# A change to a kernel

A Trainium2 kernel in raw Bass. Each change is traced through the code before it is run; then its result is given, and at the end why.

## The kernel

This version passes the check below. Parts that the changes do not touch are left out, as marked.

~~~python
import itertools
from contextlib import ExitStack
import concourse.bass as bass
from concourse import mybir
F32 = mybir.dt.float32
F32R = mybir.dt.float32r
ACT = mybir.ActivationFunctionType
ALU = mybir.AluOpType
AX_X = mybir.AxisListType.X
P = 128
LN_EPS = 1e-5
RMS_EPS = 1e-6
LOWEST = -3.0e38
def wait_from(eng, sem, count):
    if not isinstance(count, int) or count > 0:
        eng.wait_ge(sem, count)
def waits_here(eng, passed):
    eng.sem_inc(passed, 1)
def bounds(total, size):
    return [(i, min(i + size, total)) for i in range(0, total, size)]
class Memory:
    def __init__(self, nc, ctx, stage):
        self.nc, self.ctx, self.stage = nc, ctx, stage
    def sbuf(self, name, shape, dtype=F32):
        return self.ctx.enter_context(self.nc.sbuf_tensor(f"{self.stage}_{name}", shape, dtype))
    def psum(self, name, shape, dtype=F32):
        return self.ctx.enter_context(self.nc.psum_tensor(f"{self.stage}_{name}", shape, dtype))
    def sem(self, name):
        return self.ctx.enter_context(self.nc.semaphore(f"{self.stage}_{name}"))
def query_stage(nc, d):
    B, S, D = d["x"].shape
    T = B * S
    NT = T // P
    GT = min(512, T)
    NG = T // GT
    GB = GT // S
    C = D // P
    NH = d["Wq"].shape[1] // P
    HQ = 4
    BAT = NH // HQ
    PAIRS = NH * S // P
    TPG = GT // P
    RING = 4
    LAG = 3
    with ExitStack() as ctx:
# ... lines 46 to 102 left out
        XB = NG * C
# ... lines 104 to 111 left out
            def group(g):
                for k in range(BAT):
                    sp.wait_ge(qw_ready, g * NH + (k + 1) * HQ)
                    waits_here(sp, passed)
                    sp.dma_start(
                        d["qT"][bass.ds(g * GB, GB), :, k * HQ:(k + 1) * HQ, :].rearrange("b p h s -> p b (h s)"),
                        qw[:, k % 2].rearrange("p b h s -> p b (h s)")).then_inc(qw_stored[k % 2], 16)
# ... lines 119 to 144 left out
        def _(dve):
            def normalize(g):
                dve.wait_ge(rstd_ready, g + 1)
                for t in range(g * TPG, (g + 1) * TPG):
                    dve.tensor_scalar(xn[:, t], x_sb[:, t], mv[:, t, 0:1], rstd[:, t:t + 1],
                                      ALU.subtract, ALU.mult).then_inc(xn_ready, 1)
            for g in range(NG):
                dve.wait_ge(x_loaded[g], 16)
# ... lines 153 to 165 left out
            for c in range(C):
                dve.wait_ge(w_split_hi, c + 1)
                dve.tensor_tensor(w_lo[:, c], w_raw[:, c], w_hi[:, c], ALU.subtract).then_inc(w_split_lo, 1)
            for n in range(XB):
                g, c = n // C, n % C
                dve.wait_ge(hi_ready, n + 1)
                dve.tensor_tensor(xT_lo[:, c, g * GT:(g + 1) * GT], tp[n % 2][:],
                                  xT_hi[:, c, g * GT:(g + 1) * GT], ALU.subtract).then_inc(lo_ready, 1)
            dve.wait_ge(wqk_ready, 1)
            dve.wait_ge(const_ready, 5)
            dve.tensor_copy(select[:], head_ones[:]).then_inc(const_ready, 1)
            def mean_squares(g):
                dve.wait_ge(sq_summed, g * NH + NH)
                wait_from(dve, sq_turned, g)
                dve.tensor_scalar(mean_sq[:], ssq[:].rearrange("h (b s) -> h b s", s=S).unsqueeze(2).broadcast_to(
                    [NH, GB, 2, S]), 1.0 / P, RMS_EPS, ALU.mult, ALU.add).then_inc(mean_sq_ready, 1)
            def to_rows(g):
                dve.wait_ge(sq_turned, g + 1)
                for i in range(2):
                    rows = slice(i * S, (i + 1) * S)
                    dve.tensor_copy(msq[rows, bass.ds(g * GB, GB)], turned_sq[rows, :, i::2]).then_inc(msq_ready, 1)
# ... lines 187 to 217 left out
            def group(g, first):
                for h in range(NH):
                    act.wait_ge(q_ready, g * NH + (h + 1))
                    wait_from(act, sq_lo_ready, g * NH + (h - RING + 1))
                    act.activation(sq[:, h % RING], qp[h % RING][:], ACT.Square).then_inc(sq_ready, 1)
                    act.wait_ge(sq_ready, g * NH + (h + 1))
                    wait_from(act, sq_summed, g * NH + (h - RING + 1))
                    act.activation(sq_hi[:, h % RING], sq[:, h % RING], ACT.Copy).then_inc(sq_hi_ready, 1)
# ... lines 226 to 244 left out
            def sum_squares(g, h):
                pe.wait_ge(sq_lo_ready, g * NH + (h + 1))
                if h == 0:
                    wait_from(pe, mean_sq_ready, g)
                for n, part in enumerate((sq_hi, sq_lo)):
                    last = pe.matmul(ssq[:], select[:, h], part[:, h % RING], start=h == 0 and n == 0,
                                     stop=h == NH - 1 and n == 1, skip_group_check=True)
                last.then_inc(sq_summed, 1)
            def turn_squares(g):
                pe.wait_ge(mean_sq_ready, g + 1)
                wait_from(pe, msq_ready, g * 2)
                waits_here(pe, passed)
                for b in range(GB):
                    last = pe.transpose(turned_sq[:, b], mean_sq[:, b].rearrange("h a s -> h (a s)"),
                                        ident[:NH, :NH])
                last.then_inc(sq_turned, 1)
# ... lines 261 to 284 left out
def attention_stage(nc, d):
    B, S, D = d["x"].shape
    KEYS = d["keys"]
    C = D // P
    KH = d["Wk"].shape[1] // P
    NH = d["Wq"].shape[1] // P
    QPK = NH // KH
    ROWS = QPK * S
    QT = ROWS // P
    PAIRS = NH * S // P
    PADDED = d["ctxT"].shape[3]
    TILES = bounds(PADDED, P)
    NT = len(TILES)
    SLOTS = [list(range(i, min(i + 2, NT))) for i in range(0, NT, 2)]
    NS = len(SLOTS)
    GROUPS = [list(range(i, min(i + 4, NT))) for i in range(0, NT, 4)]
    NGR = len(GROUPS)
    NC = 4
    piece = (PADDED // NC) // 2 * 2
    ends = [PADDED - piece * (NC - 1 - i) for i in range(NC)]
    CHUNKS = list(zip([0] + ends[:-1], ends))
    NSC = QT * NC
    SCORES = {0: [(0, 0), (1, 0)], 1: [(0, 1), (1, 1)], 2: [(0, 2), (0, 3)], 3: [(1, 2), (1, 3)]}
    COMPLETE = {2: 0, 3: 1}
    HALVES = bounds(KEYS, KEYS // 2 + 1)
    EXPS = {3: (0, 0), 4: (1, 0), 5: (0, 1), 6: (1, 1)}
    NE = len(EXPS)
    TURNED = {0: (0, 1), 1: (0, 2), 2: (0, 3), 5: (1, 0)}
    ORDER = [c for s in sorted(SCORES) for c in SCORES[s]]
    assert NS == 7 and NGR == 4 and QT == 2 and KH == 4
    def at(b, h, off, per, more):
        return b * (KH * per) + ((h + off) * per + more)
    def moved(b, h, off):
        return b * (KH // 2 * 16) + ((h + off) // 2 * 16 + 16)
    with ExitStack() as ctx:
# ... lines 320 to 412 left out
        def j_bank(b, h, j):
            return ((h + 1) % 2 * NS + j) % 2
        def turned(b, h, j):
            off, i = (-1, j + 1) if j + 1 < NS else (0, 0)
            return off, i, ((h + off) % 2 * NS + i) % 2
        def s_bank(h, n):
            return s_ps[n % 2]
        def keys_of(tile):
            return min(TILES[tile][1], KEYS) - TILES[tile][0]
        def width(tiles):
            return TILES[tiles[-1]][1] - TILES[tiles[0]][0]
        def queries_after(b, h, scores, split):
            if scores and h == 0 and not (isinstance(b, int) and b == 0):
                split(b, KH - 1)
            if scores and h > 0 and not (isinstance(b, int) and b == B - 1):
                split(b + 1, h - 1)
        @block.sync
        def _(sp):
# ... lines 431 to 435 left out
            WEIGHTS = 16 * (2 * C + 1)
            def load_context(b):
                wait_from(sp, c_hi_ready, b * NS)
                wait_from(sp, c_lo_ready, b * NS)
                waits_here(sp, passed)
                sp.dma_start(c_raw[:], d["ctxT"][bass.ds(b, 1)].rearrange("a c p k -> (a p) c k")
                             ).then_inc(c_loaded, 16)
            def load_queries(b):
                wait_from(sp, q_lo_ready, b * KH)
                waits_here(sp, passed)
                sp.dma_start(q_raw[:].rearrange("p h r -> p (h r)"),
                             d["qT"][bass.ds(b, 1)].rearrange("a p h s -> (a p) (h s)")).then_inc(q_loaded, 16)
# ... lines 448 to 469 left out
            def store_output(b, h):
                hh = (h - 1) % KH
                bb = b if h > 0 else b - 1
                sp.wait_ge(o_ready, at(b, h, -1, 1, 1))
                waits_here(sp, passed)
                sp.dma_start(d["oT"][bass.ds(bb, 1), :, hh * QPK:(hh + 1) * QPK, :].rearrange(
                    "a p h s -> (a p) (h s)"), oT[:, hh % 2]).then_inc(o_stored[hh % 2], 16)
# ... lines 477 to 480 left out
        def _(pool):
# ... lines 482 to 508 left out
            def split_queries(b, h):
                pool.wait_ge(q_hi_ready, at(b, h, 0, 1, 1))
                pool.tensor_tensor(q_lo[:, h], q_raw[:, h], q_hi[:, h], ALU.subtract).then_inc(q_lo_ready, 1)
            def step(b, h, scores, values, project):
                if isinstance(b, int) and b < 0:
                    for hh in range(KH):
                        split_queries(0, hh)
                for j in range(NS):
                    if project:
                        if j in (2, 4, 6):
                            norms(b, h, (j - 2) // 2)
                if project:
                    norms(b, h, 3)
                queries_after(b, h, scores, split_queries)
            pipeline(pool, step)
        @block.scalar
        def _(act):
# ... lines 526 to 529 left out
            def split_context(b, j):
                a, z = TILES[SLOTS[j][0]][0], TILES[SLOTS[j][-1]][1]
                act.wait_ge(c_loaded, b * 16 + 16)
                wait_from(act, kv_ready, at(b, 0, -1, NS, NS + j + 1) - NS)
                act.activation(c_hi[:, :, a:z], c_raw[:, :, a:z], ACT.Copy).then_inc(c_hi_ready, 1)
            def split_queries(b, h):
                act.wait_ge(q_loaded, b * 16 + 16)
                wait_from(act, s_ready, at(b, h, -KH + 1, NSC, 0))
                act.activation(q_hi[:, h], q_raw[:, h], ACT.Copy).then_inc(q_hi_ready, 1)
            def exponentials(b, h, q, half):
                a, z = HALVES[half]
                act.wait_ge(shift_ready, at(b, h, 0, QT, q + 1))
                act.activation(probs[:, h % 2, q, a:z], probs[:, h % 2, q, a:z], ACT.Exp, bias=shift[:, q:q + 1],
                               scale=rqb[:, h * QT + q:h * QT + q + 1],
                               accum_out=den_parts[:, h % 2, q, half:half + 1]).then_inc(exp_ready, 1)
            def step(b, h, scores, values, project):
# ... lines 546 to 551 left out
                for j in range(NS):
# ... lines 553 to 560 left out
                    if scores and j in EXPS:
                        exponentials(b, h, *EXPS[j])
                    if j in TURNED and (scores if TURNED[j][0] == 0 else project):
                        off, g = TURNED[j]
                        w = width(GROUPS[g])
# ... lines 566 to 570 left out
                    if project:
# ... lines 572 to 579 left out
                        act.activation(k_raw[:rows, sl], kv_ps[j_bank(b, h, j)][:rows, 0:n, 0:P], ACT.Copy
                                       ).then_inc(k_copied, 1)
                    if project and h == KH - 2 and not (isinstance(b, int) and b == B - 1) and not first:
                        split_context(b + 1, j)
                queries_after(b, h, scores, split_queries)
            pipeline(act, step)
        @block.vector
        def _(dve):
            for c in range(C):
                dve.wait_ge(w_hi_ready, c + 1)
                dve.tensor_tensor(w_lo[:, c], w_raw[:, c].rearrange("p h n e -> p h (n e)"), w_hi[:, c],
                                  ALU.subtract).then_inc(w_lo_ready, 1)
            dve.wait_ge(w_loaded, 16 * (2 * C + 1))
            def split_context(b, j):
                a, z = TILES[SLOTS[j][0]][0], TILES[SLOTS[j][-1]][1]
                dve.wait_ge(c_hi_ready, b * NS + (j + 1))
                dve.tensor_tensor(c_lo[:, :, a:z], c_raw[:, :, a:z], c_hi[:, :, a:z], ALU.subtract
                                  ).then_inc(c_lo_ready, 1)
            def sum_squares(b, h, off, g):
                tiles = GROUPS[g]
                n, rows = len(tiles), width(tiles[:1])
                sl = slice(tiles[0], tiles[-1] + 1)
                dve.wait_ge(k_squared, at(b, h, off, NGR, g + 1))
                wait_from(dve, k_mean, at(b, h, off - 1, NGR, g + 1))
                dve.tensor_reduce(k_ss[:rows, sl], k_sq[:rows, 0:n], AX_X, ALU.add).then_inc(k_summed, 1)
            def denominators(b, h):
                par = (h - 1) % 2
                dve.wait_ge(exp_ready, at(b, h, -1, NE, NE))
                dve.tensor_tensor(den[:, par], den_parts[:, par, :, 0], den_parts[:, par, :, 1],
                                  ALU.add).then_inc(den_ready, 1)
                dve.wait_ge(den_ready, at(b, h, -1, 1, 1))
                wait_from(dve, rden_stored, at(b, h, -1, 16, -16))
                dve.reciprocal(rden[:, par], den[:, par]).then_inc(rden_ready, 1)
            def output(b, h):
                par = (h - 1) % 2
                dve.wait_ge(pv_done, at(b, h, -1, NS, NS))
                dve.wait_ge(rden_b_ready[par], moved(b, h, -1))
                wait_from(dve, o_stored[par], moved(b, h, -3))
                dve.tensor_tensor(oT[:, par], o_ps[:], rden_b[:, par], ALU.mult).then_inc(o_ready, 1)
            def copy_scores(b, h, q, c):
                n = ORDER.index((q, c))
                a, z = CHUNKS[c]
                z = min(z, KEYS)
                dve.wait_ge(s_ready, at(b, h, 0, NSC, n + 1))
                if n == 0:
                    wait_from(dve, pT_ready, at(b, h, -1, NS, 0))
                    wait_from(dve, max_ready, at(b, h, 0, QT, 0))
                dve.tensor_scalar(probs[:, h % 2, q, a:z], s_bank(h, n)[:, 0:z - a], 1.0, LOWEST,
                                  ALU.mult, ALU.max, accum_out=piece_max[:, q, c:c + 1]
                                  ).then_inc(s_copied, 1)
            def step(b, h, scores, values, project):
# ... lines 631 to 634 left out
                for j in range(NS):
                    if scores and j == 0 and h == 0:
                        wait_from(dve, exp_ready, at(b, 0, 0, NE, 0))
                        dve.tensor_copy(rqb[:], rq[:, bass.ds(b * PAIRS, PAIRS)]).then_inc(rqb_ready, 1)
                    if scores if j == NS - 1 else values:
                        off, i, bank = turned(b, h, j)
                        n = len(SLOTS[i])
                        rows = keys_of(SLOTS[i][0])
                        dve.wait_ge(pT_hi_ready, at(b, h, off, NS, i + 1))
                        dve.tensor_tensor(pT[:rows, bank, 0:n, 1], pT_ps[bank][:rows, 0:n], pT[:rows, bank, 0:n, 0],
                                          ALU.subtract).then_inc(pT_lo_ready, 1)
                    if values and j == NS - 1:
                        output(b, h)
                    if scores and j in SCORES:
                        copy_scores(b, h, *SCORES[j][0])
                    if j in TURNED and (scores if TURNED[j][0] == 0 else project):
                        off, g = TURNED[j]
                        w = width(GROUPS[g])
# ... lines 653 to 655 left out
                        dve.tensor_tensor(kT_lo[:, par, a:a + w], kT_ps[:, 0:w], kT_hi[:, par, a:a + w],
                                          ALU.subtract).then_inc(kT_lo_ready, 1)
                    if project:
                        n = len(SLOTS[j])
# ... lines 660 to 662 left out
                        dve.tensor_tensor(v_lo[:rows, (h + 1) % 2, sl], kv_ps[j_bank(b, h, j)][:rows, 0:n, P:2 * P],
                                          v_hi[:rows, (h + 1) % 2, sl], ALU.subtract).then_inc(v_lo_ready, 1)
                    if scores and j in SCORES:
                        copy_scores(b, h, *SCORES[j][1])
                    if scores and j in COMPLETE:
# ... lines 668 to 673 left out
                        dve.tensor_scalar(shift[:, q:q + 1], row_max[:, q:q + 1],
                                          rqb[:, h * QT + q:h * QT + q + 1], -1.0, ALU.mult, ALU.mult
                                          ).then_inc(shift_ready, 1)
                    if project and h == KH - 2 and not (isinstance(b, int) and b == B - 1) and not first:
                        split_context(b + 1, j)
                    if values and j == 0:
# ... lines 680 to 686 left out
        def _(pe):
# ... lines 688 to 704 left out
            def score_piece(b, h, q, c):
                n = ORDER.index((q, c))
                a, z = CHUNKS[c]
                groups = 1 + max(t for t in range(NT) if TILES[t][0] < z) // 4
                pe.wait_ge(kT_lo_ready, at(b, h, 0, NGR, groups))
                pe.wait_ge(q_lo_ready, at(b, h, 0, 1, 1))
                wait_from(pe, s_copied, at(b, h, 0, NSC, n - 1))
                for i, (x, y) in enumerate(((q_hi, kT_hi), (q_hi, kT_lo), (q_lo, kT_hi))):
                    last = pe.matmul(s_bank(h, n)[:, 0:z - a], x[:, h, q * P:(q + 1) * P], y[:, h % 2, a:z],
                                     start=i == 0, stop=i == 2)
                last.then_inc(s_ready, 1)
            def turn_keys(b, h, off, g):
                pe.wait_ge(k_unit_ready, at(b, h, off, NGR, g + 1))
                wait_from(pe, kT_lo_ready, at(b, h, off, NGR, g))
                for i, t in enumerate(GROUPS[g]):
                    a, z = TILES[t]
                    last = pe.transpose(kT_ps[:, i * P:i * P + z - a], k_unit[:z - a, g % 2, i], ident[:z - a, :z - a])
                last.then_inc(kT_ready, 1)
            def turn_probs(b, h, j):
                off, slot, bank = turned(b, h, j)
                behind = TILES[SLOTS[slot][-1]][1] > HALVES[0][1]
                pe.wait_ge(exp_ready, at(b, h, off, NE, NE if behind else NE // 2))
                wait_from(pe, pT_lo_ready, at(b, h, off, NS, slot - 1))
                par = (h + off) % 2
# ... lines 729 to 748 left out
            def step(b, h, scores, values, project):
                for j in range(NS):
                    if scores if j == NS - 1 else values:
                        turn_probs(b, h, j)
                    if scores and j in SCORES:
                        score_piece(b, h, *SCORES[j][0])
                    if j in TURNED and (scores if TURNED[j][0] == 0 else project):
                        turn_keys(b, h, *TURNED[j])
                    if values:
                        add_values(b, h, j)
                    if project:
                        project_slot(b, h, j)
                    if scores and j in SCORES:
                        score_piece(b, h, *SCORES[j][1])
            pipeline(pe, step)
def recurrent_stage(nc, d):
    B, S, D = d["x"].shape
    T = B * S
    C = D // P
    NH = d["Wo"].shape[0] // P
    GT = min(512, T)
    GB = GT // S
    NG = T // GT
    NT = GT // P
    BT = P // S
    E = d["experts"]
    TOP = d["top"]
    CAP = d["capacity"]
    SLOTS = E * CAP
    N_IN = 6
    with ExitStack() as ctx:
        m = Memory(nc, ctx, "rec")
        wo_hi = m.sbuf("wo_hi", [P, NH, D], F32R)
        wo_lo = m.sbuf("wo_lo", [P, NH, D], F32R)
        w_in_hi = m.sbuf("w_in_hi", [P, N_IN, C, D], F32R)
        w_in_lo = m.sbuf("w_in_lo", [P, N_IN, C, D], F32R)
        w_ro = m.sbuf("w_ro", [P, C, D])
        w_down = m.sbuf("w_down", [P, C, D])
        init = m.sbuf("init", [P, C])
        router = m.sbuf("router", [P, C, E])
# ... lines 789 to 809 left out
        before = m.sbuf("before", [P, P])
# ... lines 811 to 832 left out
        in_ps = [m.psum(f"in{i}", [P, GT]) for i in range(3)]
        t_ps = m.psum("t", [P, GT])
        l_ps = m.psum("l", [P, NT, E])
        n_ps = m.psum("n", [P, NT, E])
        wo_loaded = m.sem("wo_loaded")
        w_loaded = m.sem("w_loaded")
        consts = m.sem("consts")
        tables_set = m.sem("tables_set")
        o_loaded = [m.sem(f"o_loaded{i}") for i in range(2)]
        x_loaded = m.sem("x_loaded")
        wo_hi_ready = m.sem("wo_hi_ready")
        wo_lo_ready = m.sem("wo_lo_ready")
        w_hi_ready = m.sem("w_hi_ready")
        w_lo_ready = m.sem("w_lo_ready")
        o_hi_ready = m.sem("o_hi_ready")
        o_lo_ready = m.sem("o_lo_ready")
        xT_lo_ready = m.sem("xT_lo_ready")
        y_ready = m.sem("y_ready")
        x1_ready = m.sem("x1_ready")
        norm_step = m.sem("norm_step")
        scan_step = m.sem("scan_step")
        route_step = m.sem("route_step")
        place_step = m.sem("place_step")
        var_ready = m.sem("var_ready")
        rstd_ready = m.sem("rstd_ready")
        xn_ready = m.sem("xn_ready")
        turned = m.sem("turned")
        xT_ready = m.sem("xT_ready")
        in_ready = m.sem("in_ready")
        act_in = m.sem("act_in")
        read_by_dve = m.sem("read_by_dve")
# ... lines 864 to 880 left out
        W_F, W_I, W_V, W_GATE, W_UP, W_Q = range(N_IN)
        FILLS = ([(w, c) for c in range(C) for w in (W_F, W_I, W_V)]
                 + [(w, c) for c in range(C) for w in (W_GATE, W_UP)] + [(W_Q, c) for c in range(C)])
        NF = len(FILLS)
        BY_ACT = [n for n, (w, _) in enumerate(FILLS) if w in (W_F, W_I, W_V, W_GATE)]
        BY_DVE = [n for n, (w, _) in enumerate(FILLS) if w in (W_V, W_GATE, W_UP)]
        def groups(eng, body):
            body(0, NG > 1)
            if NG > 2:
                with eng.Fori(1, NG - 1) as g:
                    body(g, True)
            if NG > 1:
                body(NG - 1, False)
        @block.sync
        def _(sp):
            def load_x(g):
                wait_from(sp, x1_ready, g * NT)
                waits_here(sp, passed)
                sp.dma_start(x[:], d["x"][bass.ds(g * GB, GB)].rearrange("b s d -> (b s) d").rearrange(
                    "(n p) d -> p n d", p=P)).then_inc(x_loaded, 16)
            def load_output(g, t):
                wait_from(sp, o_lo_ready, g * NT + (t - 1))
                waits_here(sp, passed)
                for b in range(BT):
                    sp.dma_start(oT[:, t % 2, :, b], d["oT"][bass.ds(g * GB + t * BT + b, 1)].rearrange(
                        "a p h s -> (a p) h s")).then_inc(o_loaded[t % 2], 16)
            def body(g, more):
                if more:
                    load_x(g + 1)
                    for t in range(NT):
                        load_output(g + 1, t)
                sp.wait_ge(x2_ready, g * NT + NT)
                waits_here(sp, passed)
                sp.dma_start(d["sum0"][bass.ds(g * GT, GT)].rearrange("(n p) d -> p n d", p=P), x2[:]
                             ).then_inc(x2_stored, 16)
                sp.wait_ge(xn_ready, g * (2 * NT) + 2 * NT)
                waits_here(sp, passed)
# ... lines 918 to 945 left out
        def _(pool):
# ... lines 947 to 955 left out
            pool.affine_select(out=before[:], in_=before[:], compare_op=ALU.is_gt, fill=0.0, base=0,
                               pattern=[[1, P]], channel_multiplier=-1).then_inc(consts, 1)
            pool.iota(empty[:, :, 1], [[0, E]], base=T, channel_multiplier=1,
                      allow_small_or_imprecise_dtypes=True).then_inc(consts, 1)
            pool.iota(slot_base[:], [[-1, E]], base=SLOTS, channel_multiplier=0,
                      allow_small_or_imprecise_dtypes=True).then_inc(consts, 1)
            pool.iota(token[:], [[P, NT]], base=0, channel_multiplier=1,
                      allow_small_or_imprecise_dtypes=True).then_inc(consts, 1)
            def deviation(g, k):
                pool.wait_ge(var_ready, g * 2 + (k + 1))
                pool.tensor_tensor(rstd[:], var[:], neg_half[:], ALU.pow).then_inc(rstd_ready, 1)
            def split_output(g, t):
                pool.wait_ge(o_hi_ready, g * NT + (t + 1))
                wait_from(pool, y_ready, g * NT + (t - 1))
                pool.tensor_tensor(oT_lo[:, t % 2], oT[:, t % 2].rearrange("p h b s -> p h (b s)"), oT_hi[:, t % 2],
                                   ALU.subtract).then_inc(o_lo_ready, 1)
            def send(g, tiles):
                for t in tiles:
                    pool.wait_ge(pair_ready, g * NT + (t + 1))
                    waits_here(pool, passed)
                    for k in range(TOP):
                        pool.indirect_dma_start(
                            out=d["slots"], out_offset=bass.IndirectOffsetOnAxis(ap=place[:, t, k:k + 1], axis=0),
                            in_=pair[:, t, k], in_offset=None, bounds_check=SLOTS - 1, oob_is_err=False
                        ).then_inc(scattered, 16)
            def body(g, more):
                if more:
                    for t in range(NT // 2):
                        split_output(g + 1, t)
                if not isinstance(g, int) or g > 0:
                    send(g - 1, range(NT // 2))
                deviation(g, 1)
                if not isinstance(g, int) or g > 0:
                    send(g - 1, range(NT // 2, NT))
                if more:
                    deviation(g + 1, 0)
            for t in range(NT // 2):
                split_output(0, t)
            deviation(0, 0)
            pool.wait_ge(tables_set, 16 * (4 + NG))
# ... lines 996 to 999 left out
        def _(act):
            def split_output(g, t):
                act.wait_ge(o_loaded[t % 2], g * (NT // 2 * BT * 16) + BT * 16 * (t // 2 + 1))
                wait_from(act, y_ready, g * NT + (t - 1))
                act.activation(oT_hi[:, t % 2], oT[:, t % 2].rearrange("p h b s -> p h (b s)"), ACT.Copy
                               ).then_inc(o_hi_ready, 1)
            def body(g, more):
                for c in range(C):
                    act.wait_ge(turned, g * (2 * C) + (c + 1))
                    wait_from(act, in_ready, g * NF)
                    act.activation(xT_hi[:, c], t_ps[:], ACT.Copy).then_inc(xT_ready, 1)
                for n in BY_ACT:
                    if more and n in (BY_ACT[0], BY_ACT[3]):
                        split_output(g + 1, BY_ACT.index(n) // 3)
                    w, c = FILLS[n]
                    act.wait_ge(in_ready, g * NF + (n + 1))
                    out = {W_F: f, W_I: g_, W_V: sv, W_GATE: sv}[w]
                    if w == W_GATE:
                        act.wait_ge(gated, g * C + (c + 1))
                    act.activation(out[:, c], in_ps[n % 3][:], ACT.Tanh if w == W_F else ACT.Sigmoid
                                   ).then_inc(act_in, 1)
                for c in range(C):
                    act.wait_ge(z_ready, g * C + (c + 1))
                    act.activation(sz[:, c], z[:, c], ACT.Sigmoid).then_inc(sz_ready, 1)
                if more:
                    split_output(g + 1, 2)
                    split_output(g + 1, 3)
                for c in range(C):
                    act.wait_ge(turned, g * (2 * C) + (C + c + 1))
# ... lines 1029 to 1035 left out
            for t in range(2):
                split_output(0, t)
            act.wait_ge(w_loaded, 16 * 10)
            act.activation(w_in_hi[:], w_in, ACT.Copy).then_inc(w_hi_ready, 1)
            for t in range(2, NT):
                split_output(0, t)
            act.wait_ge(w_lo_ready, 1)
            groups(act, body)
        @block.vector
        def _(dve):
            def add_output(g, t):
                dve.wait_ge(x_loaded, g * 16 + 16)
                dve.wait_ge(y_ready, g * NT + (t + 1))
                dve.tensor_tensor(x1[:, t], y_ps[t % 2][:, 0:D], x[:, t], ALU.add).then_inc(x1_ready, 1)
            def split_output(g, t):
                dve.wait_ge(o_hi_ready, g * NT + (t + 1))
                wait_from(dve, y_ready, g * NT + (t - 1))
                dve.tensor_tensor(oT_lo[:, t % 2], oT[:, t % 2].rearrange("p h b s -> p h (b s)"), oT_hi[:, t % 2],
                                  ALU.subtract).then_inc(o_lo_ready, 1)
            def linked(step, base):
                counts = itertools.count(1)
                def link(*instructions):
                    for ins in instructions:
                        count = next(counts)
                        ins.then_inc(step, 1)
                    dve.wait_ge(step, base + count)
                    waits_here(dve, passed)
                return link
            def norm(g, k):
                src, ready = ((x1, x1_ready), (x2, x2_ready))[k]
                dve.wait_ge(ready, g * NT + NT)
                link = linked(norm_step, g * (4 * NT) + k * (2 * NT))
                link(*[dve.bn_stats(stats[:, t], src[:, t]) for t in range(NT)])
                link(*[dve.bn_aggr(mv[:, t], stats[:, t]) for t in range(NT)])
                dve.tensor_scalar(var[:], mv[:, :, 1], LN_EPS, None, ALU.add).then_inc(var_ready, 1)
                dve.wait_ge(rstd_ready, g * 2 + (k + 1))
                if k == 0:
                    wait_from(dve, xn_stored, g * 16)
                    wait_from(dve, turned, g * (2 * C))
                else:
                    dve.wait_ge(turned, g * (2 * C) + C)
                for t in range(NT):
                    dve.tensor_scalar(xn[:, t], src[:, t], mv[:, t, 0:1], rstd[:, t:t + 1],
                                      ALU.subtract, ALU.mult).then_inc(xn_ready, 1)
            def encode_places(g):
                link = linked(place_step, g * PLACE_STEPS)
                dve.wait_ge(counted, g * NT + NT)
                link(dve.scalar_tensor_tensor(out=tmp[:], in0=n_ps[:], scalar=float(-E),
                                              in1=slot_base[:].unsqueeze(1).broadcast_to([P, NT, E]),
                                              op0=ALU.mult, op1=ALU.add),
                     dve.scalar_tensor_tensor(out=kept[:], in0=n_ps[:], scalar=float(CAP), in1=chosen[:],
                                              op0=ALU.is_lt, op1=ALU.mult))
                link(dve.tensor_tensor(code[:], tmp[:], kept[:], ALU.mult))
                wait_from(dve, scattered, g * (16 * NT * TOP))
                waits_here(dve, passed)
                link(*[dve.max(code8[:, t], code[:, t]) for t in range(NT)])
            def find_weights(g):
                link = linked(place_step, g * PLACE_STEPS + 3 + NT)
                link(dve.tensor_scalar(place[:], code8[:], -1.0, float(SLOTS), ALU.mult, ALU.add),
                     dve.tensor_copy(pair[:, :, :, 1], token[:].unsqueeze(2).broadcast_to([P, NT, TOP])),
                     *[dve.tensor_tensor(same[:, t], code8[:, t].unsqueeze(2).broadcast_to([P, TOP, E]),
                                         code[:, t].unsqueeze(1).broadcast_to([P, TOP, E]), ALU.is_equal)
                       for t in range(NT)])
            def pair_weights(g):
                link = linked(place_step, g * PLACE_STEPS + 5 + 2 * NT)
                link(*[dve.tensor_tensor(same[:, t], same[:, t],
                                         probs[:, t].unsqueeze(1).broadcast_to([P, TOP, E]), ALU.mult)
                       for t in range(NT)])
                for t in range(NT):
                    dve.tensor_reduce(pair[:, t, :, 0], same[:, t], AX_X, ALU.add).then_inc(pair_ready, 1)
                for t in range(NT):
                    link(dve.tensor_tensor(taken[:], taken[:], chosen[:, t], ALU.add))
                link(dve.tensor_scalar(token[:], token[:], float(GT), None, ALU.add))
            def body(g, more):
                for c in range(C):
                    dve.wait_ge(xT_ready, g * (2 * C) + (c + 1))
                    wait_from(dve, in_ready, g * NF)
                    dve.tensor_tensor(xT_lo[:, c], t_ps[:], xT_hi[:, c], ALU.subtract).then_inc(xT_lo_ready, 1)
                later = not isinstance(g, int) or g > 0
                if later:
                    encode_places(g - 1)
                link = linked(scan_step, g * (3 * C))
                for c in range(C):
                    n = c * 3 + 2
                    dve.wait_ge(act_in, g * len(BY_ACT) + (n + 1))
                    dve.tensor_tensor(sv[:, c], in_ps[n % 3][:], sv[:, c], ALU.mult).then_inc(read_by_dve, 1)
                    dve.wait_ge(read_by_dve, g * len(BY_DVE) + (c + 1))
                    dve.tensor_tensor(g_[:, c], g_[:, c], sv[:, c], ALU.mult).then_inc(gated, 1)
                    dve.wait_ge(gated, g * C + (c + 1))
                    fs = f[:, c].rearrange("p (b s) -> p b s", s=S)[:, :, 0]
                    gs = g_[:, c].rearrange("p (b s) -> p b s", s=S)[:, :, 0]
                    link(dve.scalar_tensor_tensor(out=gs, in0=fs, scalar=init[:, c:c + 1], in1=gs,
                                                  op0=ALU.mult, op1=ALU.add))
                    link(dve.memset(fs, 0.0))
                    link(dve.tensor_tensor_scan(states[:, c], f[:, c], g_[:, c], 0.0, ALU.mult, ALU.add))
                    if later and c == 0:
                        find_weights(g - 1)
                for c in range(C):
                    n = 3 * C + 2 * c
                    dve.wait_ge(act_in, g * len(BY_ACT) + (3 * C + c + 1))
                    dve.tensor_tensor(sv[:, c], in_ps[n % 3][:], sv[:, c], ALU.mult).then_inc(read_by_dve, 1)
                    dve.wait_ge(read_by_dve, g * len(BY_DVE) + (C + 2 * c + 1))
                    dve.wait_ge(in_ready, g * NF + (n + 2))
                    dve.tensor_tensor(mlp[:, c], in_ps[(n + 1) % 3][:], sv[:, c], ALU.mult
                                      ).then_inc(read_by_dve, 1)
                for c in range(C):
                    n = 5 * C + c
                    dve.wait_ge(in_ready, g * NF + (n + 1))
                    dve.tensor_tensor(z[:, c], in_ps[n % 3][:], states[:, c], ALU.mult).then_inc(z_ready, 1)
                for c in range(C):
                    dve.wait_ge(sz_ready, g * C + (c + 1))
                    dve.tensor_tensor(sz[:, c], z[:, c], sz[:, c], ALU.mult).then_inc(mixed, 1)
                if later:
                    pair_weights(g - 1)
                wait_from(dve, x2_stored, g * 16)
                for t in range(NT):
                    dve.wait_ge(out_ready, g * NT + (t + 1))
                    dve.tensor_tensor(x2[:, t], in_ps[t % 3][:, 0:D], x1[:, t], ALU.add).then_inc(x2_ready, 1)
                if more:
                    dve.wait_ge(x2_ready, g * NT + NT)
                    add_output(g + 1, 0)
                    split_output(g + 1, 2)
                    add_output(g + 1, 1)
                norm(g, 1)
                if more:
                    split_output(g + 1, 3)
                    add_output(g + 1, 2)
                link = linked(route_step, g * (3 + 2 * NT))
                dve.wait_ge(logits, g * NT + NT)
                link(dve.tensor_reduce(top_logit[:], l_ps[:], AX_X, ALU.max))
                dve.tensor_scalar(top_logit[:], top_logit[:], -1.0, None, ALU.mult).then_inc(top_ready, 1)
                dve.wait_ge(exp_ready, g * NT + NT)
                link(dve.reciprocal(resum[:], esum[:]))
                link(dve.tensor_tensor(probs[:], expd[:], resum[:].unsqueeze(2).broadcast_to([P, NT, E]), ALU.mult))
                link(*[dve.max(top8[:, t], probs[:, t]) for t in range(NT)])
                link(*[dve.match_replace(rest[:, t], top8[:, t], probs[:, t], -1.0) for t in range(NT)])
                dve.tensor_scalar(chosen[:], rest[:], 0.0, None, ALU.is_lt).then_inc(chosen_ready, 1)
                if more:
                    add_output(g + 1, 3)
                    norm(g + 1, 0)
            PLACE_STEPS = 4 * NT + 6
# ... lines 1177 to 1179 left out
            dve.wait_ge(wo_hi_ready, 1)
            dve.tensor_tensor(wo_lo[:], wo, wo_hi[:], ALU.subtract).then_inc(wo_lo_ready, 1)
            dve.wait_ge(w_hi_ready, 1)
            dve.tensor_tensor(w_in_lo[:], w_in, w_in_hi[:], ALU.subtract).then_inc(w_lo_ready, 1)
            for t in range(NT):
                if t >= 2:
                    split_output(0, t)
                add_output(0, t)
            norm(0, 0)
# ... lines 1189 to 1191 left out
            find_weights(NG - 1)
            pair_weights(NG - 1)
        @block.tensor
        def _(pe):
            pe.wait_ge(wo_lo_ready, 1)
            pe.wait_ge(consts, 12)
            def turn(g, k):
                pe.wait_ge(xn_ready, g * (2 * NT) + (k + 1) * NT)
                for c in range(C):
                    wait_from(pe, xT_ready, g * (2 * C) + (k * C + c))
                    wait_from(pe, xT_lo_ready, g * C + (C if k else c))
                    for t in range(NT):
                        last = pe.transpose(t_ps[:, t * P:(t + 1) * P], xn[:, t, c * P:(c + 1) * P], ident[:])
                    last.then_inc(turned, 1)
                pe.wait_ge(xT_ready, g * (2 * C) + (k + 1) * C)
                pe.wait_ge(xT_lo_ready, g * C + C)
            def project_output(g, t):
                pe.wait_ge(o_lo_ready, g * NT + (t + 1))
                wait_from(pe, x1_ready, g * NT + (t - 1))
                n = 0
                for o, w in ((oT_hi, wo_hi), (oT_hi, wo_lo), (oT_lo, wo_hi)):
                    for h in range(NH):
                        last = pe.matmul(y_ps[t % 2][:, 0:D], o[:, t % 2, h], w[:, h], start=n == 0,
                                         stop=n == 3 * NH - 1)
                        n += 1
                last.then_inc(y_ready, 1)
            def body(g, more):
                turn(g, 0)
                for n, (w, c) in enumerate(FILLS):
                    p = n - 3
                    if p >= 0:
                        if p in BY_DVE:
                            pe.wait_ge(read_by_dve, g * len(BY_DVE) + (BY_DVE.index(p) + 1))
                        else:
                            pe.wait_ge(act_in, g * len(BY_ACT) + (BY_ACT.index(p) + 1))
                    else:
                        wait_from(pe, x2_ready, g * NT)
                    i = 0
# ... lines 1230 to 1234 left out
                    last.then_inc(in_ready, 1)
                if more:
                    project_output(g + 1, 0)
                    project_output(g + 1, 1)
                pe.wait_ge(mixed, g * C + C)
                for t in range(NT):
# ... lines 1241 to 1248 left out
                    last.then_inc(out_ready, 1)
                if more:
                    project_output(g + 1, 2)
                turn(g, 1)
                wait_from(pe, exp_ready, g * NT)
                for t in range(NT):
# ... lines 1255 to 1257 left out
                    last.then_inc(logits, 1)
                if more:
                    project_output(g + 1, 3)
                pe.wait_ge(chosen_ready, g + 1)
# ... lines 1262 to 1271 left out
def expert_stage(nc, d):
    B, S, D = d["x"].shape
    T = B * S
    C = D // P
    E = d["experts"]
    NT = T // P
    F = d["w_gate"].shape[2]
    U = 8
    AHEAD = 5
    PIECES = 4
    assert F == P and E % U == 0 and E // U >= 2 and NT % PIECES == 0
    with ExitStack() as ctx:
# ... lines 1284 to 1323 left out
        NP = NT // PIECES
        def experts(eng, body):
            body(0, False)
            if E > 2 * U:
                with eng.Fori(1, E // U - 1) as i:
                    body(i, False)
            body(E // U - 1, True)
# ... lines 1331 to 1333 left out
            def body(i, last):
                for k in range(0, U, 2):
                    wait_from(sp, y_ready, i * U + (k - U + 2))
                    waits_here(sp, passed)
                    for buf, name in ((wg, "w_gate"), (wu, "w_up")):
                        sp.dma_start(buf[:, k:k + 2].rearrange("p e c f -> p (e c) f"),
                                     d[name][bass.ds(i * U + k, 2)].rearrange(
                                         "a (c p) f -> p (a c) f", p=P)).then_inc(w_loaded[k // 2], 16)
                    sp.dma_start(wd[:, k:k + 2], d["w_down"][bass.ds(i * U + k, 2)].rearrange(
                        "a p n -> p a n")).then_inc(w_loaded[k // 2], 16)
# ... lines 1344 to 1356 left out
        def _(pool):
# ... lines 1358 to 1363 left out
            def gather(i, k):
                wait_from(pool, turned, i * U + (k - U + 1))
                pool.wait_ge(rows_ready, i * U + (k + 1))
                waits_here(pool, passed)
                pool.indirect_dma_start(out=xg[:, k], out_offset=None, in_=d["tokens"],
                                        in_offset=bass.IndirectOffsetOnAxis(ap=rows[:, k:k + 1], axis=0),
                                        bounds_check=last_row, oob_is_err=True).then_inc(gathered[k], 16)
            for k in range(AHEAD):
                gather(0, k)
            def body(i, last):
                for k in range(U):
                    if not (last and k + AHEAD >= U):
                        gather(i + (k + AHEAD) // U, (k + AHEAD) % U)
                    pool.wait_ge(yw_ready, i * U + (k + 1))
                    wait_from(pool, added[k % 2], i * (U // 2 * 16) + k // 2 * 16)
                    waits_here(pool, passed)
                    pool.indirect_dma_start(out=d[f"sum{k % 2}"],
                                            out_offset=bass.IndirectOffsetOnAxis(ap=rows[:, k:k + 1], axis=0),
                                            in_=yw[:, k], in_offset=None, bounds_check=last_row,
                                            oob_is_err=True, compute_op=ALU.add).then_inc(added[k % 2], 16)
            experts(pool, body)
        @block.scalar
        def _(act):
            def columns(i, k):
                act.wait_ge(turned, i * U + (k + 1))
                wait_from(act, gu_ready, i * U + (k - 1))
                act.activation(xT[:, k % 2], t_ps[k % 2][:], ACT.Copy).then_inc(xT_ready, 1)
            def sigmoid(i, k):
                act.wait_ge(gu_ready, i * U + (k + 1))
                act.activation(sig[:, k % 2], gu_ps[k % 2][:, 0], ACT.Sigmoid).then_inc(sig_ready, 1)
            def body(i, last):
                for k in range(U):
                    if not (last and k + 2 >= U):
                        columns(i + (k + 2) // U, (k + 2) % U)
                    if not (last and k + 1 >= U):
                        sigmoid(i + (k + 1) // U, (k + 1) % U)
                    act.wait_ge(y_ready, i * U + (k + 1))
                    wait_from(act, added[k % 2], i * (U // 2 * 16) + (k // 2 - U // 2 + 1) * 16)
                    act.activation(yw[:, k], y_ps[k % 2][:], ACT.Copy, scale=weight[:, bass.ds(i * U + k, 1)]
                                   ).then_inc(yw_ready, 1)
# ... lines 1404 to 1414 left out
            def take_rows(i, k):
                wait_from(dve, added[k % 2], i * (U // 2 * 16) + (k // 2 - U // 2 + 1) * 16)
                dve.tensor_copy(rows[:, k:k + 1], ids[:, bass.ds(i * U + k, 1)]).then_inc(rows_ready, 1)
            for k in range(AHEAD):
                take_rows(0, k)
            def body(i, last):
                for k in range(U):
                    if not (last and k + AHEAD >= U):
                        take_rows(i + (k + AHEAD) // U, (k + AHEAD) % U)
                    dve.wait_ge(sig_ready, i * U + (k + 1))
                    dve.tensor_tensor(gate[:, k % 2], gu_ps[k % 2][:, 0], sig[:, k % 2], ALU.mult
                                      ).then_inc(gate_ready, 1)
                    dve.wait_ge(gate_ready, i * U + (k + 1))
                    dve.tensor_tensor(hid[:, k % 2], gu_ps[k % 2][:, 1], gate[:, k % 2], ALU.mult
                                      ).then_inc(hid_ready, 1)
# ... lines 1430 to 1437 left out
            def turn(i, k):
                pe.wait_ge(gathered[k], i * 16 + 16)
                wait_from(pe, xT_ready, i * U + (k - 1))
                for c in range(C):
                    last = pe.transpose(t_ps[k % 2][:, c], xg[:, k, c * P:(c + 1) * P], ident[:])
                last.then_inc(turned, 1)
            def gate_up(i, k):
                pe.wait_ge(w_loaded[k // 2], i * 48 + 48)
                pe.wait_ge(xT_ready, i * U + (k + 1))
                wait_from(pe, hid_ready, i * U + (k - 1))
                for n, w in enumerate((wg, wu)):
                    for c in range(C):
                        last = pe.matmul(gu_ps[k % 2][:, n], w[:, k, c], xT[:, k % 2, c], start=c == 0,
                                         stop=c == C - 1)
                last.then_inc(gu_ready, 1)
            def down(i, k):
                pe.wait_ge(hid_ready, i * U + (k + 1))
                wait_from(pe, yw_ready, i * U + (k - 1))
                pe.matmul(y_ps[k % 2][:], hid[:, k % 2], wd[:, k], start=True, stop=True).then_inc(y_ready, 1)
# ... lines 1457 to 1459 left out
            def body(i, last):
                for k in range(U):
                    if not (last and k + 2 >= U):
                        turn(i + (k + 2) // U, (k + 2) % U)
                    if not (last and k + 1 >= U):
                        gate_up(i + (k + 1) // U, (k + 1) % U)
                    down(i, k)
            experts(pe, body)
def perceiver_layer(nc, d):
    B, S, D = d["x"].shape
    T = B * S
    experts, top, capacity = d["routerT"].shape[1], 8, P
    NH = d["Wq"].shape[1] // P
    KH = d["Wk"].shape[1] // P
    def scratch(name, shape):
        return nc.dram_tensor(f"scratch_{name}", shape, F32).ap()
# ... lines 1476 to 1484 left out
def kernel(**inputs):
# ... lines 1486 to 1490 left out
    B, K, D = context.shape
# ... lines 1492 to 1507 left out
    d = {name: nc.dram_tensor(name, a.shape, mybir.dt.from_np(a.dtype), kind="ExternalInput").ap()
         for name, a in arrays.items()}
    d["keys"] = K
    d["out"] = nc.dram_tensor("out", given["x"].shape, F32, kind="ExternalOutput").ap()
# ... lines 1512 to 1515 left out
~~~

## The check

Each version is built for the chip and then run in the instruction-level simulator with its race detector on. The run must end, and the outputs must be finite and agree with the reference within bounds. A version can fail by a data race, a semaphore race, a deadlock, NaN or inf, wrong values, a read of memory that it has not written, or a refusal by the build. The simulator fills memory that was never written with NaN and refuses most reads of bytes that still belong to an earlier tile.

## Change 1, to the kernel above

~~~diff
--- before.py
+++ after.py
@@ -1130,6 +1130,8 @@
                     link(dve.tensor_tensor_scan(states[:, c], f[:, c], g_[:, c], 0.0, ALU.mult, ALU.add))
                     if later and c == 0:
                         find_weights(g - 1)
+                    if later and c == 1 and not more:
+                        pair_weights(g - 1)
                 for c in range(C):
                     n = 3 * C + 2 * c
                     dve.wait_ge(act_in, g * len(BY_ACT) + (3 * C + c + 1))
@@ -1145,8 +1147,10 @@
                 for c in range(C):
                     dve.wait_ge(sz_ready, g * C + (c + 1))
                     dve.tensor_tensor(sz[:, c], z[:, c], sz[:, c], ALU.mult).then_inc(mixed, 1)
-                if later:
+                if later and more:
                     pair_weights(g - 1)
+                if more:
+                    split_output(g + 1, 2)
                 wait_from(dve, x2_stored, g * 16)
                 for t in range(NT):
                     dve.wait_ge(out_ready, g * NT + (t + 1))
@@ -1154,7 +1158,6 @@
                 if more:
                     dve.wait_ge(x2_ready, g * NT + NT)
                     add_output(g + 1, 0)
-                    split_output(g + 1, 2)
                     add_output(g + 1, 1)
                 norm(g, 1)
                 if more:
~~~

### Trace

1. Diff, in order.
 - Hunk 1: in the scan loop, at `c == 1` of the last group, `pair_weights(g - 1)` is added. It touches `same`, `probs`, `pair`, `taken`, `chosen`, `token`, `place_step`, `pair_ready`.
 - Hunk 2: the old call is limited to `later and more`; `split_output(g + 1, 2)` is added before the x2 loop. It touches `oT`, `oT_hi`, `oT_lo[:, 0]`, `o_hi_ready`, `y_ready`, `o_lo_ready`.
 - Hunk 3: the old `split_output(g + 1, 2)` between `add_output(g + 1, 0)` and `add_output(g + 1, 1)` goes.

2. Does the moved `pair_weights` keep the `place_step` counts? With NT = 4, encode makes 3 + 4 = 7, find makes 2 + 4 (total 13), pair makes 4 + 4 + 1 (total 22 = `4 * NT + 6`). Order is still encode, find (`c == 0`), pair (`c == 1`), and its `link` is local, so the scan's `link` is undisturbed. The counts hold.

3. Are its operands ready, and free to overwrite? `same` comes from `find_weights`, whose `link` waits. `taken` was last read for the counts of g-1, and `dve.wait_ge(counted, g * NT + NT)` in `encode_places(g - 1)` covers that. `pair` is covered by the `scattered` wait there. The new `probs` are written later, in the route part of g. The call needs C >= 2; the value of D is not printed. Given C >= 2, hunk 1 closes.

4. Can the moved split deadlock? It waits `o_hi_ready` at (g+1)*4 + 3 and `y_ready` at (g+1)*4 + 1. ScalarE issues its t = 2 split after the `sz` sigmoids, which need only `z_ready`, already given. PE runs `project_output(g + 1, 0)` before `pe.wait_ge(mixed, ...)`. SP loads t = 2 after `o_lo_ready` (g+1)*4 + 1. Every one is reachable without `x2_ready` of g, so no cycle.

5. Is slot 0 of `oT_lo` free? `wait_from(dve, y_ready, g * NT + (t - 1))` with g+1 and t = 2 asks that projection 0 be done, which last read slot 0. That data hazard closes.

6. Who increments `o_lo_ready`? Pool does for t = 0, 1 (`for t in range(NT // 2): split_output(g + 1, t)`); VectorE does for t = 2, 3. The waits count a shared total, so VectorE's t = 2 increment must follow Pool's t = 1. Is that still ordered?

7. Old order, g = 0: VectorE first waited `out_ready`. PE issues the matmuls behind `out_ready` after `project_output(1, 1)`, whose `pe.wait_ge(o_lo_ready, g * NT + (t + 1))` is value 6. At that point only Pool's increments 5 and 6 existed, so VectorE's came as 7. The prologue does likewise: `add_output(0, 1)` waits `y_ready` 2 ahead of `split_output(0, 2)`.

8. New order, g = 0: VectorE's t = 2 split waits `o_hi_ready` 7 and `y_ready` 5. `y_ready` 5 proves projection 0, hence Pool's t = 0 and `o_lo_ready` 5. `o_hi_ready` 7 proves ScalarE's t = 0, 1, 2; ScalarE's t = 2 asks only `y_ready` 5 and `o_loaded[0]`, and SP's load of t = 2 asks `o_lo_ready` 5. None of these asks for Pool's t = 1.

9. Does another wait on VectorE reach past Pool's t = 1? In body 0 the earlier waits are `xT_ready`, `in_ready`, `act_in`, `sz_ready`, and its own. The printed PE waits in the fills name `act_in`, `read_by_dve` and `x2_ready`, none from Pool's split. `rstd_ready` of `deviation(g, 1)` comes later, in `norm(g, 1)`. For g > 0, `scattered` in `encode_places(g - 1)` concerns the sends of earlier bodies. Nothing closes it.

10. Consequence: `o_lo_ready` 6 can be met by Pool t = 0 plus Pool t = 1, or by Pool t = 0 plus VectorE t = 2. PE's `project_output(1, 1)` waits on 6 and then reads `oT_lo[:, 1]`; SP's `load_output(1, 3)` waits on 6 and overwrites `oT[:, 1]`, which Pool t = 1 reads. The Trainium skill says the engines run in parallel and synchronize only through semaphores, so Pool being early in practice orders nothing.

11. Hunk 3's remaining order: `add_output(g + 1, 1)` still waits `y_ready`; t = 3 still follows `norm(g, 1)`, whose `rstd_ready` wait is for `deviation(g, 1)`, which Pool runs after its t = 1 split, so it is ordered.

12. Weighing: hunk 1 holds given C >= 2. The fault is two unordered engines incrementing `o_lo_ready` under a wait either can satisfy; unordered data accesses on slot 1 follow from that same wait. It needs a group with `more`, which the code is built around. The forecast is a semaphore race on `o_lo_ready`, ahead of any wrong value.

Verdict before the run: it fails with a semaphore race (chance of passing: 7 in 100).

### Result

The version failed with a semaphore race.

~~~text
SemaphoreRace: DVE (I-8741) increments semaphore 184:rec_o_lo_ready from 6 to 7 and is not ordered after SP (I-7906)'s wait for it >= 6, which can be met by Pool (I-8059) (incremented it to 6) and also by this update: on hardware the wait may pass after either.
~~~

## Trying a fix

Steps 6 to 10 of the trace hold the fault: VectorE's moved t = 2 split is I-8741, raising `rec_o_lo_ready` from 6 to 7, I-7906 is SP's wait for 6, and Pool's I-8059 is the t = 1 split. The repair orders VectorE's increment after Pool's.

~~~diff
--- before.py
+++ after.py
@@ -1151,4 +1151,5 @@
                     pair_weights(g - 1)
                 if more:
+                    dve.wait_ge(o_lo_ready, g * NT + (NT + 2))
                     split_output(g + 1, 2)
                 wait_from(dve, x2_stored, g * 16)
~~~

For g = 0 the new wait is for 6, so VectorE's increment follows both Pool increments that SP and PE count. Pool's t = 1 split needs ScalarE's t = 1 split, issued among the activations before the `sz` sigmoids, and `y_ready` 4 from the previous group. Neither needs this VectorE work, so no cycle appears. The early split stays ahead of the x2 loop. The remaining risk is the moved `pair_weights`, whose unprinted neighbours and C were not exercised to the end. Chance of passing: 91 in 100.

The patched version passed the check.

The run confirms that the patched version passes; it was not run on a chip. The new wait puts VectorE's increment after both of Pool's, which cures the fault. It gives up the freedom of VectorE's t = 2 split to run beside Pool's t = 1 split. The early split and the moved `pair_weights` stay, passed only together. No other printed `split_output` call needs the wait.

## Why change 1 failed

The deciding rule is that, for a wait for at least a count, an increment it did not count is safe when ordered after the wait, or after the increments that it counted. The message shows a case of neither. Before the change the `out_ready` waits gave the second order: PE gives `out_ready` after `project_output(1, 1)`, which waits for Pool's t = 1. The Trainium skill's overview says that engines run in parallel and synchronize only through semaphores. So on a chip a late Pool lets SP overwrite `oT[:, 1]` under Pool's read, or PE read `oT_lo[:, 1]` early (not run).

The trace in hindsight. The trace reached the real cause. Steps 6 to 10 decided it: step 8 shows that `o_hi_ready` 7 and `y_ready` 5 prove Pool's t = 0 but not t = 1, and step 10 names SP's wait on 6, the one in the message. Recounted: `place_step` ends at 7, 13 and 22, as step 2 says. Step 3's `counted` argument rests on left-out PE lines, and its conclusion also on C >= 2; step 9 covers only the printed fill waits. The result settles that no unseen wait ordered VectorE's increment after SP's wait or after the increments it counted. The patched version keeps hunk 1 and the moved split, and its pass shows that the two together pass the check once VectorE waits for Pool's t = 1.

To carry over. When an instruction that increments a semaphore shared by two engines is moved earlier, check whether a wait it was moved past was what ordered it after the other engine's increment, and recount each wait that either increment could meet.
